# A change to a kernel

A Trainium2 kernel in raw Bass. Each change is traced through the code before it is run; then its result is given, and at the end why.

## The inputs

From the reference program:

~~~python
kernel_name = 'mk_decoder_postln_d2_seqx_r8_086ed8'
~~~

The reference program's inputs, by name, type and shape:

~~~text
x: float32 [32, 56, 128]
ctx_1024: float32 [32, 1500, 128]
L0_attn_wq: float32 [128, 128]
L0_attn_bq: float32 [128]
L0_attn_wk: float32 [128, 128]
L0_attn_bk: float32 [128]
L0_attn_wv: float32 [128, 128]
L0_attn_bv: float32 [128]
L0_attn_wo: float32 [128, 128]
L0_attn_bo: float32 [128]
L0_xattn_Wk: float32 [128, 128]
L0_xattn_Wv: float32 [128, 128]
L0_xattn_bv: float32 [128]
L0_xattn_Wq: float32 [128, 128]
L0_xattn_bq: float32 [128]
L0_xattn_Wo: float32 [128, 128]
L0_xattn_bo: float32 [128]
L0_ffn_w_up: float32 [8, 512, 128]
L0_ffn_w_down: float32 [8, 128, 512]
L0_ffn_b_up: float32 [8, 512]
L0_ffn_b_down: float32 [8, 128]
L0_ffn_w_router: float32 [8, 128]
L1_attn_ln_g: float32 [128]
L1_attn_ln_b: float32 [128]
L1_attn_mix_w: float32 [128, 1, 3]
L1_attn_mix_b: float32 [128]
L1_attn_Wi: float32 [128, 128]
L1_attn_bi: float32 [128]
L1_attn_Wsin: float32 [128, 32]
L1_attn_bsin: float32 [32]
L1_attn_Wd: float32 [128, 32]
L1_attn_bd: float32 [32]
L1_attn_Wsel: float32 [128, 32]
L1_attn_bsel: float32 [32]
L1_attn_Wso: float32 [32, 128]
L1_attn_bso: float32 [128]
L1_attn_Wg: float32 [128, 128]
L1_attn_bg: float32 [128]
L1_attn_Wout: float32 [128, 128]
L1_attn_bout: float32 [128]
L1_xattn_ln_gamma: float32 [128]
L1_xattn_ln_beta: float32 [128]
L1_xattn_w_q: float32 [128, 1024]
L1_xattn_w_kv: float32 [128, 2048]
L1_xattn_w_out: float32 [1024, 128]
L1_xattn_b_out: float32 [128]
L1_xattn_gate: float32 [1]
L1_ffn_shared_gate: float32 [256, 128]
L1_ffn_shared_up: float32 [256, 128]
L1_ffn_shared_down: float32 [128, 256]
L1_ffn_gate_w: float32 [8, 128, 256]
L1_ffn_up_w: float32 [8, 128, 256]
L1_ffn_down_w: float32 [8, 256, 128]
L1_ffn_router_w: float32 [8, 128]
L1_ffn_routing_bias: float32 [8]
~~~

## The kernel

This version passes the check below. Parts that the changes do not touch are left out, as marked.

~~~python
from contextlib import ExitStack
import numpy as np
import concourse.bass as bass
from concourse import mybir
fp32 = mybir.dt.float32
fp32r = mybir.dt.float32r
u32 = mybir.dt.uint32
fp16 = mybir.dt.float16
ALU = mybir.AluOpType
ACT = mybir.ActivationFunctionType
AX = mybir.AxisListType
B, S, D = 32, 56, 128
SP = 64
PAIRS = B // 2
# ... lines 15 to 17 left out
CT = CB * S
C, KT, KP = 1500, 12, 125
CP = KT * 128
H0, DH0, WIN = 16, 8, 32
H1, DH1 = 16, 64
E, U0, I1 = 8, 512, 256
EPS = 1e-5
NEG = -1.0e30
def this(i, n=1, per=1):
    return i * per + (per + n)
def last(i, n=1, per=1):
    return i * per + n
class Core:
    def __init__(self, nc, ctx, dram):
        self.nc, self.ctx, self.dram = nc, ctx, dram
        self.used = []
    def sb(self, ctx, name, shape, dt=fp32):
        return ctx.enter_context(self.nc.sbuf_tensor(name, shape, dt))
    def sem(self, ctx, name):
        handle = ctx.enter_context(self.nc.semaphore(name))
        self.used.append(handle.num)
        return handle
# ... lines 40 to 49 left out
def setup_phase(k):
    nc, d = k.nc, k.dram
    with ExitStack() as ctx:
# ... lines 53 to 57 left out
        psum = ctx.enter_context(nc.psum_tensor("setup_psum", [128, 8, 512], fp32))
# ... lines 59 to 61 left out
        def _(sp):
            for name, dst in k.loads:
                sp.dma_start(dst, d[name]).then_inc(k.weights_loaded, 16)
            sp.dma_start(k.x_feat[:, :, :], d["xT"]).then_inc(x_loaded, 16)
            sp.wait_ge(pads_zeroed, 1)
            for h in range(2):
                sp.dma_start(k.x_tok[h * SP:h * SP + S, :, :], d["x_pairs"][h]).then_inc(x_loaded, 16)
            sp.wait_ge(x_loaded, 3 * 16)
# ... lines 70 to 131 left out
def open_sems(engine, per, *sems):
    for s in sems:
        engine.sem_inc(s, per)
class Tail:
    def __init__(self, k, ctx, tag, inner=None, router=None, final=False, per=None):
        sem = lambda name: k.sem(ctx, f"{tag}_{name}")
# ... lines 138 to 145 left out
        self.r_ready = sem("r_ready")
# ... lines 147 to 154 left out
        self.feat_stored = sem("feat_stored")
# ... lines 156 to 167 left out
        if router is not None:
# ... lines 169 to 171 left out
            self.logits_kept = sem("logits_kept")
        self.out = self.xn2 if inner else self.xn
        self.out_ready = self.xn2_ready if inner else self.xn_ready
    def open_vector(self, dve):
        open_sems(dve, self.per, self.r_ready, self.moments_ready, self.mean_var_ready, self.xn_ready)
        if self.inner:
            open_sems(dve, self.per, self.moments2_ready, self.mean_var2_ready, self.xn2_ready)
        if self.router is not None:
            open_sems(dve, self.per, self.logits_kept)
# ... lines 181 to 188 left out
    def open_scalar(self, act):
        open_sems(act, self.per, self.feat_stored)
        if self.router is not None:
            open_sems(act, self.per, self.xnT_kept)
    def vector_moments(self, dve, i, p):
        nc = self.k.nc
        dve.wait_ge(self.r_ready, this(i, p + 1, self.per))
        nc.vector.bn_stats(self.moments[:, p, :], self.r[:, p, :]).then_inc(self.moments_ready, 1)
        dve.wait_ge(self.moments_ready, this(i, p + 1, self.per))
        dve.sem_inc(self.aggregating, 1)
# ... lines 199 to 207 left out
    def vector_normalise(self, dve, i, p):
        nc = self.k.nc
        dve.wait_ge(self.rstd_ready, this(i, p + 1, self.per))
        if self.final:
            nc.vector.tensor_scalar(self.k.x_tok[:, bass.ds(i * self.per + p, 1), :], self.r[:, p:p + 1, :],
                                    self.mean_var[:, p, 0:1], self.rstd[:, p, :], ALU.subtract, ALU.mult)\
                .then_inc(self.xn_ready, 1)
            return
        if not self.inner:
            dve.wait_ge(self.xnT_ready, last(i, p + 1, self.per))
        dve.wait_ge(self.tok_stored, last(i, p + 1, self.per))
        nc.vector.tensor_scalar(self.xn[:, p, :], self.r[:, p, :], self.mean_var[:, p, 0:1],
                                self.rstd[:, p, :], ALU.subtract, ALU.mult).then_inc(self.xn_ready, 1)
    def vector_inner_moments(self, dve, i, p):
# ... lines 222 to 225 left out
        dve.sem_inc(self.aggregating, 1)
# ... lines 227 to 241 left out
    def pool_store(self, pool, i, p):
        pool.wait_ge(self.xn_ready, this(i, p + 1, self.per))
        pool.sem_inc(self.storing, 1)
        pool.tensor_copy(self.k.x_tok[:, bass.ds(i * self.per + p, 1), :], self.xn[:, p:p + 1, :])\
            .then_inc(self.tok_stored, 1)
    def tensor_transpose(self, pe, i, p, bank):
        pe.wait_ge(self.out_ready, this(i, p + 1, self.per))
        pe.transpose(bank, self.out[:, p, :], self.k.ident[:, :]).then_inc(self.xnT_ready, 1)
    def scalar_store(self, act, i, p, bank):
        k = self.k
        act.wait_ge(self.xnT_ready, this(i, p + 1, self.per))
        if self.router is not None:
            act.wait_ge(self.logits_ready, last(i, self.per, self.per) if p == 0 else this(i, p, self.per))
            k.nc.scalar.activation(self.xnT[:, :], bank, ACT.Copy).then_inc(self.xnT_kept, 1)
        src = bank.rearrange("p (b s) -> p b s", b=2)[:, :, 0:S]
        dst = k.x_feat[:, bass.ds(2 * (i * self.per + p), 2), :]
        if self.inner:
            gain, bias = self.inner
            k.nc.scalar.activation(dst, src, ACT.Identity, bias=bias, scale=gain)\
                .then_inc(self.feat_stored, 1)
        else:
            k.nc.scalar.activation(dst, src, ACT.Copy).then_inc(self.feat_stored, 1)
    def tensor_logits(self, pe, i, p, bank):
        pe.wait_ge(self.xnT_kept, this(i, p + 1, self.per))
        pe.matmul(bank, self.xnT[:, :], self.router[:, :], start=True, stop=True).then_inc(self.logits_ready, 1)
    def vector_logits(self, dve, i, p, bank):
        dve.wait_ge(self.logits_ready, this(i, p + 1, self.per))
        self.k.nc.vector.tensor_copy(self.k.logits[:, bass.ds(i * self.per + p, 1), :],
                                     bank.unsqueeze(1)).then_inc(self.logits_kept, 1)
class PairSteps:
    PER = 2
    def __init__(self, **lag):
        self.lag = lag
        self.fill = -(-max(lag.values()) // self.PER) * self.PER
    def count(self, i, s, lag):
        pairs = s - lag + 1
        if isinstance(i, int):
            pairs = max(min(pairs, PAIRS - i * self.PER), -i * self.PER)
        return this(i, pairs, self.PER)
    def pair(self, i, s, stage):
        d = s - self.lag[stage]
        if isinstance(i, int) and not 0 <= i * self.PER + d < PAIRS:
            return None
        return i + d // self.PER, d % self.PER
    def run(self, engine, step):
        PER = self.PER
        for s in range(self.fill):
            step(s // PER, s % PER)
        with engine.Fori(self.fill // PER, PAIRS // PER) as i:
            for s in range(PER):
                step(i, s)
        for s in range(PAIRS, PAIRS + max(self.lag.values())):
            step(s // PER, s % PER)
def self_attention_phase(k):
    nc = k.nc
    HP = H0 // 2
    steps = PairSteps(project=0, scores=1, transpose=2, attend=3, output=4, norm=5)
    PER, pair, n = steps.PER, steps.pair, steps.count
    with ExitStack() as ctx:
        t = Tail(k, ctx, "sa", per=PER)
        sem = lambda name: k.sem(ctx, "sa_" + name)
# ... lines 303 to 316 left out
        psum = ctx.enter_context(nc.psum_tensor("sa_psum", [128, 8, 512], fp32))
# ... lines 318 to 320 left out
        xbo_ready, keys_ready, scores_ready = sem("xbo_ready"), sem("keys_ready"), sem("scores_ready")
        masked, max_ready, shifted = sem("masked"), sem("max_ready"), sem("shifted")
        exp_ready, sum_ready, rinv_ready = sem("exp_ready"), sem("sum_ready"), sem("rinv_ready")
        prT_ready, prT_kept = sem("prT_ready"), sem("prT_kept")
        o_ready, o_kept, oT_ready, oT_kept, y_ready = sem("o_ready"), sem("o_kept"), sem("oT_ready"), sem("oT_kept"), sem("y_ready")
        block = ctx.enter_context(nc.Block())
        @block.sync
        def _(sp):
            for name, dst in k.late_loads:
                sp.dma_start(dst, k.dram[name]).then_inc(late_weights_loaded, 16)
            for p in range(2):
                sp.dma_start(k.ctxT[:, p, :, :], k.dram["ctxT"][2 * p:2 * p + 2, :, :].rearrange("b d c -> d b c"))\
                    .then_inc(k.ctxT_loaded[p], 16)
                sp.dma_start(k.ctxN[:, p, :, :], k.dram["ctxP"][2 * p:2 * p + 2, :, :, :].rearrange("b q t d -> q b (t d)"))\
                    .then_inc(k.ctxN_loaded[p], 16)
            sp.wait_ge(late_weights_loaded, 16 * len(k.late_loads))
        @block.gpsimd
        def _(pool):
            open_sems(pool, PER, xbo_ready, keys_ready)
            t.open_pool(pool)
            def step(i, s):
# ... lines 342 to 345 left out
                if at:
                    j, p = at
                    pool.wait_ge(k_kept, this(j, p + 1, PER))
                    pool.wait_ge(scores_ready, last(j, p + 1, PER))
# ... lines 350 to 355 left out
                if at:
                    j, p = at
                    pool.wait_ge(t.r_ready, last(j, p + 1, PER))
# ... lines 359 to 365 left out
        def _(pe):
            open_sems(pe, PER, kq_ready, v_ready, scores_ready, prT_ready, o_ready, oT_ready, y_ready)
            t.open_tensor(pe)
            pe.wait_ge(qs_zeroed, 1)
            def step(i, s):
                at = pair(i, s, "project")
                if at:
                    j, p = at
                    x = k.x_feat[:, bass.ds(2 * (j * PER + p), 2), :]
# ... lines 375 to 377 left out
                at = pair(i, s, "scores")
                if at:
# ... lines 380 to 383 left out
                    for half in range(2):
                        for hh in range(2):
                            done = nc.tensor.matmul(psum[half * SP:(half + 1) * SP, hh, 0:8 * S], qs[:, p, half, :],
                                                    kexp[:, p, half, hh * 8:(hh + 1) * 8, :], start=True, stop=True)
                    done.then_inc(scores_ready, 1)
                at = pair(i, s, "output")
                if at:
                    j, p = at
                    pe.wait_ge(o_kept, this(j, p + 1, PER))
                    pe.wait_ge(t.r_ready, this(j, p, PER))
                    nc.tensor.transpose(psum[:, 7, 0:128], on[:, p, :], k.ident[:, :]).then_inc(oT_ready, 1)
                at = pair(i, s, "transpose")
                if at:
                    j, p = at
                    pe.wait_ge(exp_ready, this(j, p + 1, PER))
# ... lines 399 to 405 left out
                    for half in range(2):
                        done = nc.tensor.matmul(psum[0:2 * S, 2, half * D:(half + 1) * D],
                                                xdup[:, p, half, :, :], k.wvT0[:, :], start=True, stop=True)
                    done.then_inc(v_ready, 1)
                at = pair(i, s, "norm")
                if at:
                    pe.wait_ge(oT_kept, n(i, s, 4))
                    pe.wait_ge(t.r_ready, n(i, s, 5))
                    t.tensor_transpose(pe, *at, psum[:, 7, 256:384])
                at = pair(i, s, "output")
                if at:
                    j, p = at
                    pe.wait_ge(oT_kept, this(j, p + 1, PER))
                    pe.wait_ge(t.feat_stored, n(i, s, 5))
# ... lines 420 to 422 left out
                if at:
# ... lines 424 to 427 left out
                    for half in range(2):
                        for hp in range(HP):
                            done = nc.tensor.matmul(psum[half * SP:(half + 1) * SP, 6, hp * 16:(hp + 1) * 16],
                                                    prT[:, p, hp, half * SP:(half + 1) * SP],
                                                    vexp[:, p, half, hp * 16:(hp + 1) * 16], start=True, stop=True)
                    done.then_inc(o_ready, 1)
            steps.run(pe, step)
        @block.vector
        def _(dve):
            open_sems(dve, PER, masked, max_ready, shifted, sum_ready, rinv_ready, o_kept, v_kept)
            t.open_vector(dve)
            dve.memset(qs[:, :, :, :], 0.0).then_inc(qs_zeroed, 1)
            def step(i, s):
                at = pair(i, s, "norm")
                if at:
                    t.vector_normalise(dve, *at)
                at = pair(i, s, "scores")
                if at:
                    j, p = at
                    dve.wait_ge(scores_ready, this(j, p + 1, PER))
                    dve.wait_ge(exp_ready, last(j, p + 1, PER))
# ... lines 449 to 453 left out
                    nc.vector.reduce_max(mx[:, p, :], sm[:, p, :, :], AX.X).then_inc(max_ready, 1)
                    dve.wait_ge(max_ready, this(j, p + 1, PER))
# ... lines 456 to 459 left out
                if at:
                    j, p = at
                    dve.wait_ge(exp_ready, this(j, p + 1, PER))
                    nc.vector.reduce_sum(rs[:, p, :], pr[:, p, :, :], AX.X).then_inc(sum_ready, 1)
                    dve.wait_ge(sum_ready, this(j, p + 1, PER))
                    nc.vector.reciprocal(rinv[:, p, :], rs[:, p, :]).then_inc(rinv_ready, 1)
# ... lines 466 to 471 left out
                at = pair(i, s, "output")
                if at:
# ... lines 474 to 476 left out
                    nc.vector.tensor_tensor(t.r[:, p, :], psum[:, 7, 128:256], xbo[:, p, :], ALU.add)\
                        .then_inc(t.r_ready, 1)
                    t.vector_moments(dve, j, p)
                at = pair(i, s, "attend")
                if at:
                    j, p = at
                    dve.wait_ge(rinv_ready, this(j, p + 1, PER))
# ... lines 484 to 489 left out
            steps.run(dve, step)
        @block.scalar
        def _(act):
            open_sems(act, PER, exp_ready, prT_kept, oT_kept, k_kept, q_kept, xdup_ready)
            t.open_scalar(act)
            act.wait_ge(qs_zeroed, 1)
            def step(i, s):
                at = pair(i, s, "project")
                if at:
# ... lines 499 to 503 left out
                    act.wait_ge(scores_ready, last(j, p + 1, PER))
                    nc.scalar.activation(qs[:, p, :, 0:S], psum[:, 3, 2 * S:4 * S].rearrange("p (b s) -> p b s", b=2),
                                         ACT.Identity, bias=k.bq0_scaled[:, :], scale=DH0 ** -0.5).then_inc(q_kept, 1)
                at = pair(i, s, "output")
                if at:
# ... lines 509 to 511 left out
                    nc.scalar.activation(oT[:, p, :], psum[:, 7, 0:128], ACT.Identity, bias=k.bv0[:, :])\
                        .then_inc(oT_kept, 1)
                at = pair(i, s, "scores")
                if at:
                    j, p = at
                    act.wait_ge(v_ready, last(j, p + 1, PER))
                    nc.scalar.activation(xdup[:, p, :, :, :], k.x_feat[:, bass.ds(2 * (j * PER + p), 2), :]
                                         .unsqueeze(2).to_broadcast([128, 2, 2, S]), ACT.Copy).then_inc(xdup_ready, 1)
                at = pair(i, s, "transpose")
                if at:
# ... lines 522 to 524 left out
                    nc.scalar.activation(prT[:, p, :, :].rearrange("p (a h) s -> p a (h s)", a=2),
                                         psum[0:2 * S, 4:6, :], ACT.Copy).then_inc(prT_kept, 1)
                at = pair(i, s, "norm")
                if at:
                    t.scalar_store(act, *at, psum[:, 7, 256:384])
                at = pair(i, s, "scores")
                if at:
                    j, p = at
                    act.wait_ge(shifted, this(j, p + 1, PER))
                    act.wait_ge(prT_ready, last(j, p + 1, PER))
                    act.wait_ge(sum_ready, last(j, p + 1, PER))
                    nc.scalar.activation(pr[:, p, :, :], sm[:, p, :, :], ACT.Exp).then_inc(exp_ready, 1)
            steps.run(act, step)
# ... lines 538 to 544 stand in the diff
        sem = lambda name: k.sem(ctx, "ca_" + name)
        qp = k.sb(ctx, "ca_qp", [128, 2, S])
        qk = k.sb(ctx, "ca_qk", [128, 2, 2, SP])
        ctxT, ctxN, ctxT_loaded, ctxN_loaded = k.ctxT, k.ctxN, k.ctxT_loaded, k.ctxN_loaded
        pr = k.sb(ctx, "ca_pr", [128, 2, CP])
        prT = k.sb(ctx, "ca_prT", [128, 2, KT, 128])
        negmax = k.sb(ctx, "ca_negmax", [128, 2, 1])
        rs = k.sb(ctx, "ca_rs", [128, 2, 1])
        rinv = k.sb(ctx, "ca_rinv", [128, 2, 1])
        xb = k.sb(ctx, "ca_xb", [128, 2, D])
# ... lines 555 to 561 stand in the diff
        prT_ready, even_kept, odd_kept = sem("prT_ready"), sem("even_kept"), sem("odd_kept")
        pv_ready, o_kept, oT_ready, oT_kept, y_ready, xb_ready = (
            sem("pv_ready"), sem("o_kept"), sem("oT_ready"), sem("oT_kept"), sem("y_ready"), sem("xb_ready"))
        k.used += k.context_semaphores
        block = ctx.enter_context(nc.Block())
        @block.sync
# ... lines 568 to 574 stand in the diff
            def load_N(i, p):
                sp.wait_ge(pv_ready, last(i, p + 1, PER))
                sp.dma_start(ctxN[:, p, :, :],
                             k.dram["ctxP"][bass.ds(4 * i + 2 * p, 2), :, :, :].rearrange("b q t d -> q b (t d)"))\
                    .then_inc(ctxN_loaded[p], 16)
            for p in range(PER):
                load_T(1, p)
            with sp.Fori(1, PAIRS // PER - 1) as i:
                for p in range(PER):
                    load_T(i + 1, p)
                    load_N(i, p)
            for p in range(PER):
                load_N(PAIRS // PER - 1, p)
        @block.gpsimd
        def _(pool):
            open_sems(pool, PER, xb_ready)
            t.open_pool(pool)
            def step(i, s):
                at = pair(i, s, "norm")
                if at:
                    t.pool_store(pool, *at)
                at = pair(i, s, "values")
                if at:
                    j, p = at
                    pool.wait_ge(t.r_ready, last(j, p + 1, PER))
                    pool.tensor_tensor(xb[:, p:p + 1, :], k.x_tok[:, bass.ds(j * PER + p, 1), :],
                                       k.cross_row[:, :].unsqueeze(1), ALU.add).then_inc(xb_ready, 1)
                at = pair(i, s, "output")
                if at:
                    t.pool_rstd(pool, *at)
            steps.run(pool, step)
        @block.tensor
        def _(pe):
            open_sems(pe, PER, qp_ready, qk_ready, scores_ready, pv_ready, oT_ready, y_ready)
            open_sems(pe, 3 * PER, prT_ready)
            t.open_tensor(pe)
            pe.wait_ge(qk_zeroed, 1)
            def transposes(j, p, r):
                for c in range(4):
                    kt = 4 * r + c
                    done = nc.tensor.transpose(psum[:, 4 + r % 2, c * 128:(c + 1) * 128],
# ... lines 616 to 622 stand in the diff
                                                ctxN[:, p, half, kt * D:(kt + 1) * D],
                                                start=(kt == 0), stop=(kt == KT - 1))
                return done
            def step(i, s):
                at = pair(i, s, "project")
                if at:
# ... lines 629 to 635 stand in the diff
                if at:
                    j, p = at
                    pe.wait_ge(qk_kept, this(j, p + 1, PER))
                    pe.wait_ge(ctxT_loaded[p], (j + 1) * 16)
                    pe.wait_ge(exp_ready, this(j, p, PER))
                    for c in range(4):
                        for half in range(2):
# ... lines 643 to 648 stand in the diff
                    pe.wait_ge(o_kept, this(j, p + 1, PER))
                    pe.wait_ge(qp_kept, n(i, s, 0))
# ... lines 651 to 669 stand in the diff
                    pe.wait_ge(ctxN_loaded[p], (j + 1) * 16)
                    pe.wait_ge(even_kept, this(j, 2 * p + 2, 2 * PER))
# ... lines 672 to 677 stand in the diff
                    pe.wait_ge(qp_kept, this(j, p + 1, PER))
                    pe.wait_ge(oT_kept, n(i, s, 4))
                    pe.wait_ge(t.feat_stored, n(i, s, 5))
                    nc.tensor.matmul(psum[:, 7, 0:2 * S], k.wk0x[:, :], qp[:, :, :], start=True, stop=True)\
# ... lines 682 to 688 stand in the diff
                    pe.wait_ge(oT_kept, this(j, p + 1, PER))
                    pe.wait_ge(qk_kept, n(i, s, 0))
                    pe.wait_ge(t.feat_stored, n(i, s, 5))
                    nc.tensor.matmul(psum[:, 7, 128:256], oT[:, p, :], k.value_out0[:, :], start=True, stop=True)\
                        .then_inc(y_ready, 1)
                at = pair(i, s, "transpose")
                if at:
# ... lines 696 to 719 stand in the diff
                    dve.wait_ge(qp_ready, this(j, p + 1, PER))
# ... lines 721 to 732 stand in the diff
                    dve.wait_ge(prT_ready, this(j, 3 * p + 1, 3 * PER))
# ... lines 734 to 739 stand in the diff
                    dve.wait_ge(y_ready, this(j, p + 1, PER))
                    dve.wait_ge(xb_ready, this(j, p + 1, PER))
                    nc.vector.scalar_tensor_tensor(t.r[:, p, :], psum[:, 7, 128:256], rinv[:, p, :], xb[:, p, :],
                                                   ALU.mult, ALU.add).then_inc(t.r_ready, 1)
                    t.vector_moments(dve, j, p)
                at = pair(i, s, "transpose")
                if at:
                    j, p = at
# ... lines 748 to 770 stand in the diff
        def _(act):
            open_sems(act, PER, exp_ready, odd_kept, o_kept, qk_kept, oT_kept)
            t.open_scalar(act)
            act.wait_ge(qk_zeroed, 1)
            def step(i, s):
                at = pair(i, s, "output")
                if at:
                    j, p = at
                    act.wait_ge(oT_ready, this(j, p + 1, PER))
                    act.wait_ge(y_ready, last(j, p + 1, PER))
                    nc.scalar.activation(oT[:, p, :], psum[:, 7, 0:128], ACT.Copy).then_inc(oT_kept, 1)
                at = pair(i, s, "transpose")
                if at:
                    j, p = at
                    act.wait_ge(prT_ready, this(j, 3 * p + 2, 3 * PER))
                    act.wait_ge(pv_ready, last(j, p + 1, PER))
                    nc.scalar.activation(prT[:, p, 4:8, :].rearrange("p a b -> p (a b)"), psum[:, 5, :],
                                         ACT.Copy).then_inc(odd_kept, 1)
# ... lines 789 to 794 stand in the diff
                    act.wait_ge(max_ready, this(j, p + 1, PER))
                    act.wait_ge(prT_ready, last(j, 3 * p + 3, 3 * PER))
# ... lines 797 to 809 stand in the diff
                    act.wait_ge(pv_ready, this(j, p + 1, PER))
                    act.wait_ge(oT_ready, last(j, p + 1, PER))
                    nc.scalar.activation(o_tok[:, p, :], psum[:, 6, 0:128], ACT.Copy).then_inc(o_kept, 1)
            steps.run(act, step)
def routing_phase(k, layer):
    nc = k.nc
    with ExitStack() as ctx:
        sem = lambda name: k.sem(ctx, f"route{layer}_{name}")
        sb = lambda name, shape, dt=fp32: k.sb(ctx, f"route{layer}_{name}", shape, dt)
        best = sb("best", [128, PAIRS, 8])
        index_u = sb("index_u", [128, PAIRS, 8], u32)
        index = sb("index", [128, PAIRS, 2])
        gap, e2, total, inv, w2 = (sb(x, [128, PAIRS, 1]) for x in ("gap", "e2", "total", "inv", "w2"))
        hot = sb("hot", [128, PAIRS, E])
        first = sb("first", [128, PAIRS, E])
        biased = sb("biased", [128, PAIRS, E])
        step_done, exp_ready, biased_ready, gap_ready = sem("step_done"), sem("exp_ready"), sem("biased_ready"), sem("gap_ready")
        fold_loaded = [sem("query_key_loaded"), sem("value_out_loaded")]
        fold_ready, fold_kept = sem("fold_ready"), sem("fold_kept")
        psum = ctx.enter_context(nc.psum_tensor(f"route{layer}_psum", [128, 8, 512], fp32))
# ... lines 830 to 844 left out
        def _(sp):
            if layer == 0:
                for x, (name, dst) in enumerate(fold_loads):
                    sp.dma_start(dst[:, :, :], k.dram[name]).then_inc(fold_loaded[x // 2], 16)
                return
            for name, loads in k.expert_loads.items():
                for array, dst in loads:
                    sp.dma_start(dst, k.dram[array]).then_inc(loaded[name], 16)
        wide = lambda v: v.to_broadcast([128, PAIRS, E])
        experts = k.expert_index[:, :].unsqueeze(1).to_broadcast([128, PAIRS, E])
# ... lines 855 to 868 left out
        def _(dve):
# ... lines 870 to 875 left out
            values = k.logits
            if layer == 1:
                nc.vector.tensor_tensor(biased[:, :, :], k.logits[:, :, :],
                                        k.router_bias_row1[:, :].unsqueeze(1).to_broadcast([128, PAIRS, E]),
                                        ALU.add).then_inc(biased_ready, 1)
                dve.wait_ge(exp_ready, 1)
                values = first
            for g in range(PAIRS):
                last_max = nc.vector.max(best[:, g, :], values[:, g, :])
            step(last_max)
            for g in range(PAIRS):
                last_index = nc.vector.max_index(index_u[:, g, :], best[:, g, :], values[:, g, :])
            step(last_index)
            step(nc.vector.tensor_copy(index[:, :, :], index_u[:, :, 0:2]))
            if layer == 0:
                nc.vector.tensor_tensor(gap[:, :, :], best[:, :, 1:2], best[:, :, 0:1], ALU.subtract).then_inc(gap_ready, 1)
                dve.wait_ge(exp_ready, 1)
# ... lines 893 to 927 left out
        def _(act):
            if layer == 1:
                act.wait_ge(biased_ready, 1)
                nc.scalar.activation(first[:, :, :], biased[:, :, :], ACT.Sigmoid).then_inc(exp_ready, 1)
            else:
                act.wait_ge(gap_ready, 1)
                nc.scalar.activation(e2[:, :, :], gap[:, :, :], ACT.Exp).then_inc(exp_ready, 1)
            for name, (source, high, low) in k.parts.items():
                split_ready(act, name)
                for e in range(NE):
                    nc.scalar.activation(high[:, e], source[:, e], ACT.Copy).then_inc(high_kept[name], 1)
            for g in range(FOLDS):
# ... lines 940 to 942 left out
                nc.scalar.activation(dst[:, h:h + 4, :], psum[:, g, :].rearrange("p (h n) -> p h n", h=4), ACT.Copy)\
                    .then_inc(fold_kept, 1)
def expert_phase(k, layer):
# ... lines 946 to 949 left out
    with ExitStack() as ctx:
# ... lines 951 to 954 left out
        sem = lambda name: k.sem(ctx, f"{tag}_{name}")
        sb = lambda name, shape, dt=fp32: k.sb(ctx, f"{tag}_{name}", shape, dt)
# ... lines 957 to 963 left out
        part = sb("part", [128, 2, CT])
        acc = sb("acc", [128, CB, S])
        mixed = sb("mixed", [128, CB, SP])
        psum = ctx.enter_context(nc.psum_tensor(f"{tag}_psum", [128, 8, 512], fp32))
# ... lines 968 to 992 left out
        def _(pool):
# ... lines 994 to 998 left out
            def chunk(i, tail, first=False, end=False):
                pool.wait_ge(spread_ready, last(i, E, E))
                pool.tensor_copy(wc[:, :, :], k.expert_weights[:, bass.ds(i * CK, CK), :]).then_inc(wc_ready, 1)
# ... lines 1002 to 1027 left out
        def _(sp):
            if not final:
                return
            with sp.Fori(0, CHUNKS) as i:
                sp.wait_ge(t.xn_ready, n(i, CK - 1))
                for h in range(2):
                    sp.dma_start(k.out[bass.ds(i * CB, CB), :, :].rearrange("(g h) s d -> h s g d", h=2)[h],
                                 k.x_tok[h * SP:h * SP + S, bass.ds(i * CK, CK), :]).then_inc(out_stored, 16)
            sp.wait_ge(out_stored, CHUNKS * 2 * 16)
        @block.tensor
        def _(pe):
# ... lines 1039 to 1048 left out
            def chunk(i, tail, first=False, end=False):
                x = (x_hi[:, :], x_lo[:, :])
                def spread_weights(e):
                    if e >= 2:
                        pe.wait_ge(spread_kept, this(i, e - 1, E))
                    if not first:
                        if 0 <= e - 3 < CK:
                            pe.wait_ge(t.r_ready, last(i, e - 2, CK))
# ... lines 1057 to 1072 left out
                def project(e):
                    pe.wait_ge(part_ready, slot(i, e))
                    if not first and not final and 0 <= e - 3:
                        pe.wait_ge(t.feat_stored, last(i, min(e - 2, CK), CK))
# ... lines 1077 to 1085 left out
                if not first:
                    pe.wait_ge(t.r_ready, last(i, 0, CK))
# ... lines 1088 to 1097 left out
            def tail(i, e, at, after=False):
                if at == 0 and 0 <= e - 1 < CK:
                    if e == 1:
                        pe.wait_ge(acc_ready, this(i, NE - 1, NE - 1))
                    if after:
                        pe.wait_ge(spread_kept, this(i, E, E))
                        if e >= 3:
                            pe.wait_ge(t.r_ready, this(i, e - 2, CK))
# ... lines 1106 to 1109 left out
                if at == 2 and 0 <= e - 3 < CK and not final:
                    if after:
                        pe.wait_ge(part_ready, this(i, NE, NE))
                        if e >= 5:
                            pe.wait_ge(t.feat_stored, this(i, e - 4, CK))
# ... lines 1115 to 1119 left out
        def _(dve):
# ... lines 1121 to 1140 left out
            def chunk(i, tail, first=False, end=False):
# ... lines 1142 to 1163 left out
                def weigh(e):
# ... lines 1165 to 1183 left out
                    elif e < E:
                        dve.wait_ge(spread_kept, this(i, e + 1, E))
                        nc.vector.tensor_tensor(part[:, e % 2, :], src, spread[:, e % 3, :], ALU.mult).then_inc(part_ready, 1)
                    else:
                        nc.vector.tensor_copy(part[:, e % 2, :], src).then_inc(part_ready, 1)
# ... lines 1189 to 1204 left out
            def tail(i, e, at, after=False):
                p = e - 1
                if at == 1 and 0 <= p < CK:
                    dve.wait_ge(y_ready, n(i, p))
                    nc.vector.tensor_tensor(t.r[:, p:p + 1, :], psum[:, 6 + e % 2, 0:128].unsqueeze(1),
                                            k.x_tok[:, bass.ds(i * CK + p, 1), :], ALU.add).then_inc(t.r_ready, 1)
# ... lines 1211 to 1223 left out
        def _(act):
# ... lines 1225 to 1229 left out
            def x_high(i):
                act.wait_ge(up_ready, last(i, NT, NT) if layer == 0 else last(i, 2 * NT, 2 * NT))
                nc.scalar.activation(x_hi[:, :].rearrange("p (b s) -> p b s", b=CB), k.x_feat[:, bass.ds(i * CB, CB), :],
                                     ACT.Copy).then_inc(x_hi_ready, 1)
            x_high(0)
            def chunk(i, tail, first=False, end=False):
                def high(u):
# ... lines 1237 to 1240 left out
                    nc.scalar.activation(hid_hi[:, e % 2, j, :], hid[:, u % HR, :], ACT.Copy).then_inc(hi_ready, 1)
# ... lines 1242 to 1277 left out
def state_space_phase(k):
    nc = k.nc
    N1 = 32
    with ExitStack() as ctx:
        sem = lambda name: k.sem(ctx, "ss_" + name)
        sb = lambda name, shape: k.sb(ctx, "ss_" + name, shape)
# ... lines 1284 to 1293 left out
        psum = ctx.enter_context(nc.psum_tensor("ss_psum", [128, 8, 512], fp32))
        zeroed, h_ready, xb_ready, xb2_ready = sem("zeroed"), sem("h_ready"), sem("xb_ready"), sem("xb2_ready")
        step_done, proj_ready, act_ready = sem("step_done"), sem("proj_ready"), sem("act_ready")
        state_out_ready, out_ready, r_ready = sem("state_out_ready"), sem("out_ready"), sem("r_ready")
# ... lines 1298 to 1300 left out
        xT_ready, feat_stored, tok_stored = sem("xT_ready"), sem("feat_stored"), sem("tok_stored")
# ... lines 1302 to 1469 left out
def cross_attention_phase(k):
    nc = k.nc
    W = C // 3
# ... lines 1473 to 1482 left out
    NR = 3
# ... lines 1484 to 1494 left out
    with ExitStack() as ctx:
        t = Tail(k, ctx, "xa", router=k.router1, per=1)
        sem = lambda name: k.sem(ctx, "xa_" + name)
        sb = lambda name, shape, dt=fp32: k.sb(ctx, "xa_" + name, shape, dt)
        q_full = sb("q_full", [128, 2, S, H1])
        q_hi, q_lo = sb("q_hi", [128, 2, S, H1], fp32r), sb("q_lo", [128, 2, S, H1], fp32r)
        ctxT, ctxP = sb("ctxT", [128, C]), sb("ctxP", [128, CP])
# ... lines 1502 to 1506 left out
        negmax, rs, rinv = sb("negmax", [128, 2, 1]), sb("rs", [128, 2, 1]), sb("rinv", [128, 2, 1])
# ... lines 1508 to 1511 left out
        psum = ctx.enter_context(nc.psum_tensor("xa_psum", [128, 8, 512], fp32))
        ctxT_loaded, ctxP_loaded = sem("ctxT_loaded"), sem("ctxP_loaded")
        top_spread, top_ready, unit_ready, scale_ready = sem("top_spread"), sem("top_ready"), sem("unit_ready"), sem("scale_ready")
        q_ready, q_kept, q_hi_ready, q_lo_ready = sem("q_ready"), sem("q_kept"), sem("q_hi_ready"), sem("q_lo_ready")
        c_hi_ready, c_lo_ready, splitting = sem("c_hi_ready"), sem("c_lo_ready"), sem("splitting")
        issuing = sem("issuing")
        n_scaled, n_hi_ready, n_lo_ready = sem("n_scaled"), sem("n_hi_ready"), sem("n_lo_ready")
        scores_ready, max_ready, exp_ready = sem("scores_ready"), sem("max_ready"), sem("exp_ready")
        total_ready, rinv_ready = sem("total_ready"), sem("rinv_ready")
# ... lines 1521 to 1525 left out
        pv_ready, on_kept = sem("pv_ready"), sem("on_kept")
# ... lines 1527 to 1668 left out
        def _(pe):
# ... lines 1670 to 1675 left out
            def project(i, c):
# ... lines 1677 to 1680 left out
            def scores(i, s):
# ... lines 1682 to 1695 left out
            def values(i, g, part):
                units, b = GROUP_UNITS[g], g // 2
                m = len(units)
                if part == 0:
                    pe.wait_ge(n_lo_ready, this(i, b + 1, 2))
                    pe.wait_ge(on_kept, this(i, g, NG))
                    for s in units:
                        if s not in TURNED:
                            pe.wait_ge(transposed[s], (i + 1) * 16)
                for s in units:
                    if s in TURNED:
                        pe.wait_ge(turn_kept[s], this(i, part + 1, NR))
                out = psum[:, 6, 0:128 * m].rearrange("p (a b) -> p a b", a=m)
                s0 = P_SLOT[units[0]]
                for kt in range(part * KT // m, (part + 1) * KT // m):
                    nh, nl = (v[:, b, kt * 128:(kt + 1) * 128] for v in (n_hi, n_lo))
                    ph, pl = (prT[:, s0:s0 + m, x * KT + kt, :] for x in range(2))
                    nc.tensor.matmul(out, nh, ph, start=(kt == 0), stop=False)
                    nc.tensor.matmul(out, nh, pl, start=False, stop=False)
                    done = nc.tensor.matmul(out, nl, ph, start=False, stop=(kt == KT - 1))
                if part == m - 1:
                    done.then_inc(pv_ready, 1)
            def turn(i, u, r, first=False, end=False):
# ... lines 1719 to 1732 left out
                for j in range(KT // NR):
                    for x in range(2):
                        kt = r * (KT // NR) + j
# ... lines 1736 to 1793 left out
        def _(dve):
# ... lines 1795 to 1798 left out
            def maximum(i, s):
                bank = 3 * (s % 2)
                top = (bank + 1) * 512 + W
# ... lines 1802 to 1941 left out
    sb = lambda name, shape, dt=fp32: k.sb(ctx, name, shape, dt)
# ... lines 1943 to 1954 left out
    sb = lambda name, shape, dt=fp32: k.sb(ctx, name, shape, dt)
# ... lines 1956 to 1977 left out
    k.logits = sb("logits", [128, PAIRS, E])
# ... lines 1979 to 1981 left out
    sem = lambda name: k.sem(ctx, name)
# ... lines 1983 to 2000 left out
    sb = lambda name, shape: k.sb(ctx, name, shape)
# ... lines 2002 to 2007 left out
def declare_context_ring(k, ctx):
    k.ctxT = k.sb(ctx, "ctxT", [128, 2, 2, C])
    k.ctxN = k.sb(ctx, "ctxN", [128, 2, 2, KT * D])
    k.ctxT_loaded = [ctx.enter_context(k.nc.semaphore(f"ctxT_loaded{p}")) for p in range(2)]
    k.ctxN_loaded = [ctx.enter_context(k.nc.semaphore(f"ctxN_loaded{p}")) for p in range(2)]
# ... lines 2013 to 2019 left out
    sb = lambda name, shape: k.sb(ctx, name, shape)
# ... lines 2021 to 2032 left out
    ctx = a["ctx_1024"]
# ... lines 2034 to 2106 left out
~~~

## The check

Each version is built for the chip and then run in the instruction-level simulator with its race detector on. The run must end, and the outputs must be finite and agree with the reference within bounds. A version can fail by a data race, a semaphore race, a deadlock, NaN or inf, wrong values, a read of memory that it has not written, or a refusal by the build. The simulator fills memory that was never written with NaN and refuses most reads of bytes that still belong to an earlier tile. The race detector takes semaphore waits and drains, with what follows from them, as order. Queue order serves between TensorE's matmuls and transposes, except in the row-tile case below; on another engine it does not order a compute instruction's write after an earlier compute instruction's read, whatever the distance. It also counts as data races, when nothing orders them, two engines on one PSUM bank and 32-partition quadrant, reads included; two matmuls from different row tiles of one tiling mode into one bank and quadrant; and two Pool instructions in which different Q7 cores both read or both write the same 16 partitions, the cores being counted from each operand's start partition. A wait on an engine's compute instruction covers its earlier compute instructions. Most reads of SBUF or PSUM bytes last written under another tensor's name are refused, padding included.

## Change 1, to the kernel above

~~~diff
--- before.py
+++ after.py
@@ -538,7 +538,7 @@
 def context_attention_phase(k):
     nc = k.nc
     Q4 = C // 4
-    steps = PairSteps(project=0, scores=1, transpose=2, values=3, output=4, norm=5)
+    steps = PairSteps(project=0, scores=1, transpose=2, values=3, output=4, norm=5, logits=6)
     PER, pair, n = steps.PER, steps.pair, steps.count
     with ExitStack() as ctx:
         t = Tail(k, ctx, "ca", router=k.router0, per=PER)
@@ -555,7 +555,8 @@
         o_tok = k.sb(ctx, "ca_o_tok", [128, 2, 128])
         oT = k.sb(ctx, "ca_oT", [128, 2, 128])
         psum = ctx.enter_context(nc.psum_tensor("ca_psum", [128, 8, 512], fp32))
-        tops = k.sb(ctx, "ca_tops", [128, PAIRS])
+        tops = k.sb(ctx, "ca_tops", [128, 2 * PAIRS])
+        issuing = sem("issuing")
         top_ready, ctx_max_ready = sem("top_ready"), sem("ctx_max_ready")
         qk_zeroed, qp_ready, qp_kept, qk_ready, qk_kept = sem("qk_zeroed"), sem("qp_ready"), sem("qp_kept"), sem("qk_ready"), sem("qk_kept")
         scores_ready, max_ready, exp_ready, rinv_ready = sem("scores_ready"), sem("max_ready"), sem("exp_ready"), sem("rinv_ready")
@@ -568,7 +569,9 @@
         def _(sp):
             def load_T(i, p):
                 sp.wait_ge(scores_ready, last(i, p + 1, PER))
-                sp.wait_ge(top_ready, last(i, p + 1, PER))
+                sp.sem_inc(issuing, 1)
+                sp.wait_ge(top_ready, last(i, 2 * p + 2, 2 * PER))
+                sp.sem_inc(issuing, 1)
                 sp.dma_start(ctxT[:, p, :, :],
                              k.dram["ctxT"][bass.ds(4 * i + 2 * p, 2), :, :].rearrange("b d c -> d b c"))\
                     .then_inc(ctxT_loaded[p], 16)
@@ -616,7 +619,7 @@
                                                pr[:, p, kt * 128:(kt + 1) * 128], k.ident[:, :])
                 done.then_inc(prT_ready, 1)
             def values(p, part):
-                for kt in range(part * KT // 2, (part + 1) * KT // 2):
+                for kt in range(part * KT // 3, (part + 1) * KT // 3):
                     for half in range(2):
                         done = nc.tensor.matmul(psum[half * SP:(half + 1) * SP, 6, 0:D],
                                                 prT[:, p, kt, half * SP:(half + 1) * SP],
@@ -629,7 +632,6 @@
                     j, p = at
                     pe.wait_ge(qk_kept, n(i, s, 1))
                     pe.wait_ge(t.r_ready, n(i, s, 5))
-                    pe.wait_ge(t.logits_kept, n(i, s, 6))
                     nc.tensor.matmul(psum[:, 7, 0:2 * S], k.wqT0x[:, :], k.x_feat[:, bass.ds(2 * (j * PER + p), 2), :],
                                      start=True, stop=True).then_inc(qp_ready, 1)
                 at = pair(i, s, "scores")
@@ -643,6 +645,19 @@
                             done = nc.tensor.matmul(psum[half * SP:(half + 1) * SP, c, 0:Q4], qk[:, p, half, :],
                                                     ctxT[:, p, half, c * Q4:(c + 1) * Q4], start=True, stop=True)
                     done.then_inc(scores_ready, 1)
+                at = pair(i, s, "logits")
+                if at:
+                    pe.wait_ge(qp_kept, n(i, s, 0))
+                    pe.wait_ge(t.r_ready, n(i, s, 5))
+                    t.tensor_logits(pe, *at, psum[:, 7, 384:384 + E])
+                at = pair(i, s, "transpose")
+                if at:
+                    j, p = at
+                    pe.wait_ge(exp_ready, this(j, p + 1, PER))
+                    pe.wait_ge(even_kept, this(j, 2 * p, 2 * PER))
+                    transposes(j, p, 0)
+                    pe.wait_ge(odd_kept, this(j, p, PER))
+                    transposes(j, p, 1)
                 at = pair(i, s, "output")
                 if at:
                     j, p = at
@@ -651,19 +666,6 @@
                     pe.wait_ge(t.logits_kept, n(i, s, 6))
                     nc.tensor.transpose(psum[:, 7, 0:128], o_tok[:, p, :], k.ident[:, :])\
                         .then_inc(oT_ready, 1)
-                at = pair(i, s, "transpose")
-                if at:
-                    j, p = at
-                    pe.wait_ge(exp_ready, this(j, p + 1, PER))
-                    pe.wait_ge(even_kept, this(j, 2 * p, 2 * PER))
-                    transposes(j, p, 0)
-                    pe.wait_ge(odd_kept, this(j, p, PER))
-                    transposes(j, p, 1)
-                at = pair(i, s, "norm")
-                if at:
-                    pe.wait_ge(qp_kept, n(i, s, 0))
-                    pe.wait_ge(oT_kept, n(i, s, 4))
-                    t.tensor_transpose(pe, *at, psum[:, 7, 256:384])
                 at = pair(i, s, "values")
                 if at:
                     j, p = at
@@ -672,6 +674,14 @@
                     pe.wait_ge(odd_kept, this(j, p + 1, PER))
                     pe.wait_ge(o_kept, this(j, p, PER))
                     values(p, 0)
+                at = pair(i, s, "norm")
+                if at:
+                    pe.wait_ge(t.logits_kept, n(i, s, 6))
+                    pe.wait_ge(oT_kept, n(i, s, 4))
+                    t.tensor_transpose(pe, *at, psum[:, 7, 256:384])
+                at = pair(i, s, "values")
+                if at:
+                    values(at[1], 1)
                 at = pair(i, s, "project")
                 if at:
                     j, p = at
@@ -682,7 +692,7 @@
                         .then_inc(qk_ready, 1)
                 at = pair(i, s, "values")
                 if at:
-                    values(at[1], 1).then_inc(pv_ready, 1)
+                    values(at[1], 2).then_inc(pv_ready, 1)
                 at = pair(i, s, "output")
                 if at:
                     j, p = at
@@ -696,24 +706,23 @@
                     j, p = at
                     pe.wait_ge(even_kept, this(j, 2 * p + 1, 2 * PER))
                     transposes(j, p, 2)
-                at = pair(i, s, "norm")
-                if at:
-                    pe.wait_ge(t.feat_stored, n(i, s, 5))
-                    pe.wait_ge(t.r_ready, n(i, s, 4))
-                    pe.wait_ge(qk_kept, n(i, s, 0))
-                    t.tensor_logits(pe, *at, psum[:, 7, 384:384 + E])
             steps.run(pe, step)
         @block.vector
         def _(dve):
-            open_sems(dve, PER, max_ready, rinv_ready, qp_kept, top_ready)
-            open_sems(dve, 2 * PER, even_kept)
+            open_sems(dve, PER, max_ready, rinv_ready, qp_kept)
+            open_sems(dve, 2 * PER, even_kept, top_ready)
             t.open_vector(dve)
             dve.memset(pr[:, :, C:CP], 0.0)
             dve.memset(qk[:, :, :, :], 0.0).then_inc(qk_zeroed, 1)
+            def top(i, s, half):
+                at = pair(i, s, "scores")
+                if at:
+                    j, p = at
+                    if half == 0:
+                        dve.wait_ge(ctxT_loaded[p], (j + 1) * 16)
+                    nc.vector.tensor_reduce(tops[:, bass.ds(j * 2 * PER + 2 * p + half, 1)], ctxT[:, p, half, :], AX.X,
+                                            ALU.max, apply_absolute_value=True).then_inc(top_ready, 1)
             def step(i, s):
-                at = pair(i, s, "norm")
-                if at:
-                    t.vector_normalise(dve, *at)
                 at = pair(i, s, "project")
                 if at:
                     j, p = at
@@ -721,12 +730,12 @@
                     dve.wait_ge(qk_ready, this(j, p, PER))
                     nc.vector.tensor_scalar(qp[:, :, :].rearrange("p b s -> p (b s)"), psum[:, 7, 0:2 * S], k.bq0x[:, :],
                                             D ** -0.5, ALU.add, ALU.mult).then_inc(qp_kept, 1)
-                at = pair(i, s, "scores")
-                if at:
-                    j, p = at
-                    dve.wait_ge(scores_ready, this(j, p + 1, PER))
-                    nc.vector.tensor_reduce(negmax[:, p, :], psum[:, 0:4, 0:Q4], AX.XY, ALU.max, negate=True)\
-                        .then_inc(max_ready, 1)
+                at = pair(i, s, "norm")
+                if at:
+                    t.vector_normalise(dve, *at)
+                at = pair(i, s, "logits")
+                if at:
+                    t.vector_logits(dve, *at, psum[:, 7, 384:384 + E])
                 at = pair(i, s, "transpose")
                 if at:
                     j, p = at
@@ -734,6 +743,13 @@
                     dve.wait_ge(pv_ready, last(j, p + 1, PER))
                     nc.vector.tensor_copy(prT[:, p, 0:4, :].rearrange("p a b -> p (a b)"), psum[:, 4, :])\
                         .then_inc(even_kept, 1)
+                at = pair(i, s, "scores")
+                if at:
+                    j, p = at
+                    dve.wait_ge(scores_ready, this(j, p + 1, PER))
+                    nc.vector.tensor_reduce(negmax[:, p, :], psum[:, 0:4, 0:Q4], AX.XY, ALU.max, negate=True)\
+                        .then_inc(max_ready, 1)
+                top(i, s, 0)
                 at = pair(i, s, "output")
                 if at:
                     j, p = at
@@ -748,23 +764,12 @@
                     dve.wait_ge(t.r_ready, last(j, p + 1, PER))
                     dve.wait_ge(exp_ready, this(j, p + 1, PER))
                     nc.vector.reciprocal(rinv[:, p, :], rs[:, p, :]).then_inc(rinv_ready, 1)
-                at = pair(i, s, "norm")
-                if at:
-                    t.vector_logits(dve, *at, psum[:, 7, 384:384 + E])
-                at = pair(i, s, "transpose")
-                if at:
-                    j, p = at
                     dve.wait_ge(prT_ready, this(j, 3 * p + 3, 3 * PER))
                     nc.vector.tensor_copy(prT[:, p, 8:12, :].rearrange("p a b -> p (a b)"), psum[:, 4, :])\
                         .then_inc(even_kept, 1)
-                at = pair(i, s, "scores")
-                if at:
-                    j, p = at
-                    dve.wait_ge(ctxT_loaded[p], (j + 1) * 16)
-                    nc.vector.tensor_reduce(tops[:, bass.ds(j * PER + p, 1)], ctxT[:, p, :, :], AX.XY, ALU.max,
-                                            apply_absolute_value=True).then_inc(top_ready, 1)
+                top(i, s, 1)
             steps.run(dve, step)
-            dve.wait_ge(top_ready, last(PAIRS // PER, PER, PER))
+            dve.wait_ge(top_ready, last(PAIRS // PER, 2 * PER, 2 * PER))
             nc.vector.tensor_reduce(k.ctx_max[:, :], tops[:, :], AX.X, ALU.max).then_inc(ctx_max_ready, 1)
             dve.wait_ge(ctx_max_ready, 1)
         @block.scalar
@@ -789,6 +794,13 @@
                 at = pair(i, s, "norm")
                 if at:
                     t.scalar_store(act, *at, psum[:, 7, 256:384])
+                at = pair(i, s, "project")
+                if at:
+                    j, p = at
+                    act.wait_ge(qk_ready, this(j, p + 1, PER))
+                    act.wait_ge(scores_ready, last(j, p + 1, PER))
+                    nc.scalar.activation(qk[:, p, :, 0:S], psum[:, 7, 0:2 * S].rearrange("p (b s) -> p b s", b=2),
+                                         ACT.Copy).then_inc(qk_kept, 1)
                 at = pair(i, s, "scores")
                 if at:
                     j, p = at
@@ -797,13 +809,6 @@
                     act.wait_ge(rinv_ready, last(j, p + 1, PER))
                     nc.scalar.activation(pr[:, p, 0:C].rearrange("p (a c) -> p a c", a=4), psum[:, 0:4, 0:Q4],
                                          ACT.Exp, bias=negmax[:, p, :], accum_out=rs[:, p, :]).then_inc(exp_ready, 1)
-                at = pair(i, s, "project")
-                if at:
-                    j, p = at
-                    act.wait_ge(qk_ready, this(j, p + 1, PER))
-                    act.wait_ge(scores_ready, last(j, p + 1, PER))
-                    nc.scalar.activation(qk[:, p, :, 0:S], psum[:, 7, 0:2 * S].rearrange("p (b s) -> p b s", b=2),
-                                         ACT.Copy).then_inc(qk_kept, 1)
                 at = pair(i, s, "values")
                 if at:
                     j, p = at
~~~

### Trace

1. Hunks in order.
- `steps` gains `logits=6`.
- `tops` grows to [128, 32], and an `issuing` semaphore is added.
- `load_T` waits `top_ready` at `last(i, 2p+2, 4)` and gains two `sem_inc`s.
- `values` is cut in thirds (bank 6).
- PE project loses its `logits_kept` wait.
- PE logits (bank 7, 384:392) becomes a stage of its own after scores. Transposes 0 and 1 (banks 4, 5) move ahead of output. Norm (bank 7, 256:384) moves between value parts. The old norm block at the end, which held the waits on `feat_stored` n5, `r_ready` n4 and `qk_kept` n0, is removed.
- DVE: `top` is split into halves, `top_ready` opens at 4, and blocks are reordered.
- The final `top_ready` wait changes.
- ACT: project moves ahead of scores.

2. Step range. The largest lag is now 6, so `fill` is 6 as before. Static steps are 0..5, Fori runs 3..7, and the tail runs s=16..21. Step 21 is new and holds logits of pair 15 only: `pair(10, 1, "logits")` has d=-5, 20-5=15, giving (7, 1).

3. Tops. Is the index in bounds? j*4+2p+half runs 0..31 for j 0..7, and `tops` has 32 columns. `top_ready` opens at 4 and takes two increments per pair, ending at 36. The final wait is last(8,4,4)=36. `load_T(1,0)` waits for 6, which is 4 plus both halves of pair 0, and `load_T(1,1)` waits for 8. Each reload of `ctxT[:, p]` therefore follows both of its reads. Half 1 reads after half 0's `ctxT_loaded` wait on the same engine, so it is covered. `[128, C]` reduced over X into one column is legal. `issuing` is never waited on and nothing depends on its value.

4. Values thirds. KT=12 gives 0..3, 4..7, 8..11. Start is at kt=0, stop at kt=11, and `pv_ready` is attached to part 2. Between the parts PE writes only bank 7, so the bank 6 groups are undisturbed.

5. Deadlock, for a middle step s.
- PE order: qp, scores, logits(s-6), transposes 0/1, oT, values 0, norm(s-5), values 1, qk, values 2, y, transposes 2.
- ACT order: oT, odd, store, qk, exp, o.
- DVE order: qp, normalise, logits, even 1, max, top, y, reciprocal/even 2, top.
- PE logits needs `xnT_kept` of s-6, produced in ACT step s-1.
- The ACT store of s-5 needs `logits_ready` of s-6, which PE issues earlier in the same step.
- PE oT needs `logits_kept` n6, and DVE reaches that before it needs `prT_ready`.
- DVE y needs PE y, which needs `qk_kept`. ACT now produces that before exp. Exp needs DVE max, which precedes y.
- `even_kept` 2p+1 comes from DVE before y.
No cycle appears.

6. `xnT` is a single buffer. Is it overwritten early? For p=0 the store waits last(i,2,2)=2i+2, and for p=1 it waits 2i+3. Each is the opening 2 plus every earlier pair's logits. The overwrite is ordered.

7. Bank 7, middle step. PE qp waits `qk_kept` n1 and `r_ready` n5, so the previous qk and y reads are done. The dropped `logits_kept` wait is covered by the same wait in the previous step's output or norm block. The store's second read of bank 7 is covered by `feat_stored` n5 in the previous step's project and output blocks. PE logits then waits `qp_kept` n0 and `r_ready` n5. PE oT waits `qp_kept` and `logits_kept`. Norm waits `oT_kept` and `logits_kept`. qk waits `feat_stored`. y waits `qk_kept`. Each reader is closed before the next PE write.

8. Bank 7 in the tail. The cover for `feat_stored` comes from project (pairs to 15, so s≤15) and output (s≤19). Who waits for the store of pair 15, which runs at step 20?
- Step 20 on PE: logits of pair 14, then norm of pair 15 (`t.tensor_transpose(... psum[:, 7, 256:384])`). The output index would be 16 and the project index 20, so both return None and no `feat_stored` wait is issued.
- Step 21 on PE: `qp_kept` n0 clamps to 18, and `r_ready` n5 has pairs clamped to -4, which gives 20+2-4=18. Both are already met. `tensor_logits` waits `xnT_kept` at this(7,2,2)=18, then writes `psum[:, 7, 384:392]` on all partitions.

9. What does `xnT_kept`=18 prove? In `scalar_store` it is attached to the first ACT instruction, `activation(self.xnT, bank, Copy)`. The second, `activation(dst, src, ACT.Copy).then_inc(self.feat_stored, 1)`, also reads bank 7, 256:384, and comes after it. Completion of the first covers earlier work, not this later read. The logits matmul of pair 15 can therefore write bank 7 while ScalarE is still reading it. The columns are disjoint, but the Trainium skill's PSUM page makes the conflict one of bank and quadrant, not address, for a TensorE write against a ScalarE read.

10. Does some other path order them? DVE's work at step 21 is `vector_logits`, after `logits_ready`. It also reads bank 7 with no `feat_stored` wait, a second unordered pair against the same ACT read. Nothing on PE between norm(15) and logits(15) waits on ACT other than through `xnT_kept`. The removed block held `pe.wait_ge(t.feat_stored, n(i, s, 5))` right before the logits, which ordered exactly this.

11. Is pair 14 also open? Its store is at step 19, where the output of pair 15 waits `feat_stored` n(9,1,5), which is this(9,-3,2)=17: 2 plus pairs 0..14. It is closed, so only the last pair is exposed.

12. Weighing. Indices, counts and values hold, and no cycle was found. The one fault is at step 21: the logits matmul of pair 15 on bank 7 against ScalarE's second read of bank 7 for pair 15. It is unordered on every run, and ACT begins that read right when the first copy ends, just as the matmul is released. The forecast is a data race by PSUM bank conflict.

Verdict before the run: it fails with a data race (chance of passing: 5 in 100).

### Result

The version failed with a data race.

~~~text
PsumBankConflict: PSUM bank conflict (core 0): PE WRITE(ca_psum) and the earlier Activation READ(ca_psum) both use PSUM bank 7, partitions 0-31, and nothing orders them: the earlier instruction is Activation instruction #225 and engine PE is only synchronized with Activation instructions through #224.
Prior Instruction I-3008 : ACT Activation out=[dt.float32@x_feat_set+1680:[[1792, 128], [1, 112]]] in=[dt.float32@ca_psum_set+3840:[[4096, 128], [64, 2], [1, 56]], 0, 1, 0] func=ActivationFunctionType.Copy  update:S[ca_feat_stored]++1
Current Instruction I-2399 :  PE Matmult wait:S[ca_xnT_kept]>=18 out=[dt.float32@ca_psum_set+3968:[[4096, 128], [1, 8]]] in=[dt.float32@router0_set:[[8, 128], [1, 8]], dt.float32@ca_xnT_set:[[128, 128], [1, 128]]] start_tensor_calc=True stop_tensor_calc=True tile_size=(128, 128) tile_position=(0, 0)  update:S[ca_logits_ready]++1
~~~

## Trying a fix

Steps 8 to 10 found this fault. Activation #225, `I-3008`, is pair 15's `ca_feat_stored` copy. PE matmul `I-2399` waits only for `ca_xnT_kept` at 18, reaching #224. The logits block needs the store count through lag 6.

~~~diff
--- before.py
+++ after.py
@@ -650,4 +650,5 @@
                     pe.wait_ge(qp_kept, n(i, s, 0))
                     pe.wait_ge(t.r_ready, n(i, s, 5))
+                    pe.wait_ge(t.feat_stored, n(i, s, 6))
                     t.tensor_logits(pe, *at, psum[:, 7, 384:384 + E])
                 at = pair(i, s, "transpose")
~~~

At step 21, `n(10, 1, 6)` is 20 + 2 - 4 = 18, the opening 2 plus sixteen stores, so the matmul and the DVE read behind it follow `I-3008`. The store of pair s-6 needs only PE work of step s-1, so no cycle appears; lag 5 would deadlock, because its transpose comes later in the step. No memory is added. A second fault hidden behind the first at the end of the run remains the main risk, and it looks small. Chance of passing: 90 in 100.

The patched version passed the check.

The run confirms that the added wait removes the conflict; it does not test the chip, where the patched version was not run. It is a cure, and it gives up the last logits matmul's overlap with the second copy. The forecast's "needs only PE work of step s-1" leaves out DVE's normalise and ACT's `oT` copy, both of which PE's norm waits for; they belong to step s-1 too, so no cycle follows.

## Why change 1 failed

The rule, from the stated check and the Trainium skill's PSUM page, goes by bank and quadrant, so disjoint columns do not help. That page measures a TensorE write against a ScalarE read raising `PSUM_COLLISION` and corrupting reads. An overlap on a chip would do harm. Before the change, the norm block's own `feat_stored` wait protected the logits, in the tail too.

The trace in hindsight. The forecast before the change's run was right. Steps 8 and 9 decided it, and both hold.

Step 10's second pair, DVE's `vector_logits` read against the same ACT read, is closed in the patched version, because DVE waits for `logits_ready` from a matmul that now follows `feat_stored`. The patched version keeps the reordering, and its pass in the simulator agrees with the `top_ready` and deadlock findings of steps 3 and 5.

To carry over. When a stage is moved to a later step and its old block's waits are deleted, run the tail steps by hand, where the stages that lent their waits have no pair. Check also that the waits that remain cover every earlier reader of the same PSUM bank and quadrant on another engine, the last one included.
